# A change to a kernel

A Trainium2 kernel in raw Bass. Each change is traced through the code before it is run; then its result is given, and at the end why.

## The inputs

From the reference program:

~~~python
kernel_name = 'mk_macaron_d2_jaxref_r8_c2bab6'
~~~

The reference program's inputs, by name, type and shape:

~~~text
L0_attn_x: float32 [4, 1024, 128]
L0_attn_qkv_w: float32 [384, 128]
L0_attn_qkv_b: float32 [384]
L0_attn_proj_w: float32 [128, 128]
L0_attn_proj_b: float32 [128]
L0_ffn_W_r: float32 [128, 128]
L0_ffn_W_k: float32 [128, 128]
L0_ffn_W_v: float32 [128, 128]
L0_ffn_mu_r: float32 [128]
L0_ffn_mu_k: float32 [128]
L1_attn_Wq: float32 [128, 128]
L1_attn_bq: float32 [128]
L1_attn_Wk: float32 [128, 128]
L1_attn_bk: float32 [128]
L1_attn_Wv: float32 [128, 128]
L1_attn_bv: float32 [128]
L1_attn_Wo: float32 [128, 128]
L1_attn_bo: float32 [128]
L1_ffn_norm_scale: float32 [128]
L1_ffn_w_router: float32 [8, 128]
L1_ffn_w_up: float32 [8, 512, 128]
L1_ffn_w_down: float32 [8, 128, 256]
~~~

## The kernel

This version passes the check below. Parts that the changes do not touch are left out, as marked.

~~~python
from contextlib import ExitStack
import numpy as np
import concourse.bass as bass
from concourse import mybir
F32 = mybir.dt.float32
BF16 = mybir.dt.bfloat16
I32 = mybir.dt.int32
U32 = mybir.dt.uint32
ALU = mybir.AluOpType
ACT_FN = mybir.ActivationFunctionType
AX_X = mybir.AxisListType.X
P = 128
BATCH, SEQ, DIM = 4, 1024, 128
TOKENS = BATCH * SEQ
TILES = TOKENS // P
TPB = SEQ // P
BANK = 512
TPG = BANK // P
GROUPS = TILES // TPG
HEADS, HD = 16, 8
VW = HD + 1
EXPERTS, TOPK, HIDDEN = 8, 2, 256
LN_EPS, RMS_EPS = 1e-5, 1e-6
GUESS = float(0x5F3759DF)
HALVES = 2
HALF = TILES // HALVES
HALF_GROUPS = GROUPS // HALVES
# ... lines 28 to 30 left out
SLOT_TILES = HALF * TOPK + EXPERTS - 1
SLOTS = SLOT_TILES * P
UNIT = 2
UNITS = (SLOT_TILES + UNIT - 1) // UNIT
NG, NB, AHEAD, RING = 4, 2, 3, 8
# ... lines 36 to 46 left out
PAIRS = HEADS // 2
HPG = 4
HEAD_GROUPS = HEADS // HPG
# ... lines 50 to 62 left out
L_LAG, L_START, NQ, NS, NST = HEAD_GROUPS, 1, 3, 8, 3
# ... lines 64 to 71 left out
        self.count, self.use, self.after, self.count_at = [0] * 8, {}, {}, {}
    def fill(self, key, bank):
        self.use[key] = (bank, self.count[bank])
# ... lines 75 to 77 left out
        self.after[stage] = list(self.count)
def attention_queries(b):
    yield OTHER, ("norm", b, 0)
    for half in range(HALVES):
# ... lines 82 to 93 left out
    for half in range(HALVES):
# ... lines 95 to 150 left out
def side_mixes(first, last):
    out = []
    for j in range(first, last, 2):
        out += after_each_other(side_mix(j), side_mix(j + 1), 2)
    return out
def after_each_other(first, second, lag):
    first, second = list(first), list(second)
    out = first[:lag]
    first = first[lag:]
    while first or second:
        out += first[:1] + second[:1]
        first, second = first[1:], second[1:]
    return out
def route_part(r, part, tiles):
    g = range(part * HALF_GROUPS // 2, (part + 1) * HALF_GROUPS // 2)
# ... lines 166 to 171 left out
def route_slots(r):
    for c in range(TOPK):
# ... lines 174 to 179 left out
def transfers(kind, r):
    return [(kind, r, at, c) for at in range(HALF) for c in range(TOPK)]
def plan_start(k):
# ... lines 183 to 185 left out
    side = [(kind, g) for kinds in (("mn",), ("mt",), ("mk", "mr"), ("mv",), ("ms",)) for g in (2, 3) for kind in kinds]
    later = [("x_stats", g) for g in range(4, GROUPS)]
    for _, piece in attention_queries(0):
        k.start.append(piece)
        if piece[0] == "norms" and later:
            k.start.append(later.pop(0))
        elif piece[0] == "split":
            k.start.append(side.pop(0))
# ... lines 194 to 197 left out
    for piece in k.start:
        if piece[0] in MIX_BANKS:
            k.banks.fill((piece[0], 0, piece[1]), MIX_BANKS.index(piece[0]) + 4 * (piece[1] == 1))
        elif key := bank_key(piece):
            k.banks.fill(key, 4 + ring % 4)
            ring += 1
    k.banks.end("start")
def plan_attention(k):
    k.true_after = {}
    works, k.a_plan, k.a_sums = [], [], []
    begin = {0: [list(attention_queries(1)) + list(attention_maxima(1))]}
    for b in range(2, BATCH):
        mixed = ("factors", b * TPB, (b + 1) * TPB)
        begin.setdefault(FIRST_AT[b], []).append(side_mixes(2 * b - FIRST_MIXES, 2 * b - FIRST_MIXES + 2) + [(OTHER, mixed)])
    done, next_batch = set(), 2
    for b in range(1, BATCH):
        begin.setdefault(STEPS_PER_BATCH * (b - 1) + A_LAG + 1, []).append(list(attention_values(b)))
    scatters = []
    for n in range(len(A_STEPS) + A_LAG):
# ... lines 217 to 222 left out
        if b < BATCH and {("max", b - 1), ("val", b - 1, 1, 1), ("factors", b * TPB, (b + 1) * TPB)} <= done:
            begin.setdefault(n + 1, []).append(list(attention_queries(b)) + list(attention_maxima(b)))
            next_batch += 1
        for piece in out:
            if piece[0] == "stats" and piece[2] == HALVES - 1:
                b = piece[1]
                mix = [(OTHER, ("factors", b * TPB, (b + 1) * TPB))]
                mix += side_mixes(FIRST_MIXES + 2 * b, FIRST_MIXES + 2 * b + 2)
                begin.setdefault(n + 1, []).append(mix)
        if ("ms", FIRST_MIXES + HALF_GROUPS - 1) in out:
            routes = list(route_part(0, 0, HALF)) + list(route_part(0, 1, 0)) + list(route_slots(0))
# ... lines 234 to 240 stand in the diff
        if n >= A_LAG and A_STEPS[n - A_LAG][3] == TPB - 1:
            sums = A_STEPS[n - A_LAG][:3]
            works.insert(0, list(attention_divide(*sums)))
        k.a_plan.append(out)
        k.a_sums.append(sums)
    k.a_left = works
    assert [work[0][1] for work in works] == [("div", BATCH - 1, HEAD_GROUPS - 1, HALVES - 1)] and not scatters, (works, scatters)
    order = [piece for out in k.a_plan for piece in out]
    for b in range(1, BATCH):
        assert any(("max", b) in out for out in k.a_plan[:STEPS_PER_BATCH * b])
# ... lines 251 to 253 left out
    for piece in [p for out in k.a_plan for p in out]:
        if key := bank_key(piece):
            k.banks.fill(key, AUX)
# ... lines 257 to 264 left out
    if piece[0] in MIX_BANKS:
        return (piece[0], 1, piece[1])
    if piece[0] in ("xt", "norms", "bound", "max", "div", "turn", "proj"):
        return piece
    if piece[0] in ("lxt", "lz", "lv", "lkt", "lstate", "ldiv", "lturn", "lproj", "rext", "rscore", "rcount"):
        return piece
    return None
def plan_linear(k):
    works, k.l_plan, k.l_sums = [], [], []
    first, second = k.l_more, list(linear_prepare(1))
# ... lines 275 to 289 stand in the diff
    def fill(pieces):
        nonlocal ring
        for piece in pieces:
            if key := bank_key(piece):
                k.banks.fill(key, (6, 7)[ring % 2])
                ring += 1
    fill(k.l_first)
    for n in range(len(L_STEPS) + L_LAG):
        before, state, sums = [], None, None
        if n < len(L_STEPS):
            g, c, gr = L_STEPS[n]
            if (c, gr) == (L_START, 0):
# ... lines 302 to 305 left out
                if g + 2 < GROUPS:
                    ahead = list(linear_prepare(g + 2))
                    works.append(ahead)
                    before.append(("lnorm", g + 2))
# ... lines 310 to 320 left out
        if n >= L_LAG and L_STEPS[n - L_LAG][2] == HEAD_GROUPS - 1:
            sums = (n - L_LAG) // HEAD_GROUPS
            works.insert(0, list(linear_finish(sums)))
        extra = later.get(n, []) + scatters[:1]
        scatters = scatters[1:]
        if routes:
            extra.append(routes.pop(0)[1])
        if ("lstats", HALF_GROUPS - 1) in out:
            routes += list(route_part(2, 0, HALF)) + list(route_part(2, 1, 0)) + list(route_slots(2))
        if ("lstats", HALF_GROUPS + 1) in out:
            routes += list(route_part(3, 0, TPB))
        if ("rplace", 2) in extra:
            scatters = transfers("scat", 2)
        fill(extra)
        k.l_plan.append((before, state, out, extra))
        k.l_sums.append(sums)
    k.l_left = [piece for work in works for _, piece in work] + [piece for _, piece in routes] + scatters
# ... lines 338 to 340 left out
def plan_loop(k, r):
    slots = [[] for _ in range(2 * (UNITS + 3))]
    for g in range(HALF_GROUPS):
        slots[5 + 2 * g].append(("keep", r, g))
    works = []
    if r == 0:
        works = k.a_left + [[(OTHER, ("factors", TILES - TPB, TILES - TPG))] + list(side_mix(SIDE_MIXES - 2))]
# ... lines 348 to 375 stand in the diff
        assert order.index(("mx", SIDE_MIXES - 1)) > max(order.index((kind, SIDE_MIXES - 2)) for kind in ("mk", "mr"))
    assert not works and (r != 2 or ("rweight", 3) in [piece for one in slots for piece in one])
    plan = [(slots[2 * u], slots[2 * u + 1]) for u in range(UNITS + 3)]
    k.e_plan[r] = plan
    for u in range(UNITS + 3):
        first, second = plan[u]
        if u < UNITS:
            k.banks.fill(("egt", r, u), 0)
        for piece in first:
            if key := bank_key(piece):
                k.banks.fill(key, SIDE_BANK)
        if 0 <= u - 1 < UNITS:
            for i in range(unit_width(u - 1)):
                k.banks.fill(("eup", r, u - 1, i), 2 + 2 * ((u - 1) % 2) + i)
        for piece in second:
            if key := bank_key(piece):
                k.banks.fill(key, SIDE_BANK)
        if 0 <= u - 2 < UNITS:
            k.banks.fill(("eht", r, u - 2), 6)
        if 0 <= u - 3 < UNITS:
            k.banks.fill(("edown", r, u - 3), 7)
def all_banks_free(E, k, stage):
    for bank in range(8):
# ... lines 399 to 432 left out
def dve_norm_factors(V, k, tiles=slice(0, TILES)):
    var = k.var[:, tiles]
    dve_need(V, k, k.moments_done)
    dve_then(V, k, V.tensor_scalar(var, k.moments[:, tiles, 1], LN_EPS, None, ALU.add))
    k.factors_done = dve_inverse_root(V, k, k.rstd[:, tiles], var, k.bits[:, tiles], k.part[:, tiles], k.fix[:, tiles])
# ... lines 438 to 444 left out
def pe_turn_group(T, k, key, source):
    bank, n = k.use[key]
# ... lines 447 to 451 left out
def sp_load(S, k, t):
    tiles = t["x"].rearrange("(n p) c -> p n c", p=P)
    for g in range(GROUPS):
        at = slice(g * TPG, (g + 1) * TPG)
# ... lines 456 to 466 left out
def pool_load(G, k):
    G.memset(k.ones_f[:, :], 1.0)
    G.memset(k.zeros[:, :], 0.0)
    pair = float(np.frombuffer(np.array([0x3F80, 0x3F80], np.uint16).tobytes(), np.float32)[0])
# ... lines 471 to 484 left out
    b, at = g // 2, (g % 2) * BANK
    bank, n = k.use[kind, 0, g]
# ... lines 487 to 535 left out
        bank, n = k.use[kind, 0, g]
# ... lines 537 to 540 left out
        bank, n = k.use[kind, 0, g]
# ... lines 542 to 552 left out
        b, at = g // 2, (g % 2) * BANK
        bank, n = k.use[kind, 0, g]
# ... lines 555 to 557 left out
        bank, n = k.use[kind, 0, g]
# ... lines 559 to 561 left out
        bank, n = k.use[kind, 0, g]
# ... lines 563 to 568 left out
        bank, n = k.use["mv", 0, g]
# ... lines 570 to 574 left out
def pe_side_mix(T, k):
    d, w = k.mix, k.const["mix_w"]
    def side(piece):
        kind, j = piece[0], piece[1] if len(piece) > 1 else None
        if kind not in MIX_BANKS:
            return
        key = (kind, 1, j)
        bank, n = k.use[key]
        if kind == "mt":
            T.wait_ge(k.mix_xn, FIRST_MIXES + j + 1)
            pe_turn_group(T, k, key, lambda i: side_areas(k, j)[0][:, i, :])
            return
        if n:
            T.wait_ge(k.free[bank], n)
        if kind == "mk":
            T.wait_ge(k.mix_inputs, j + 1)
            T.matmul(k.ps[:, bank, :], w[:, 1, :], d.mixed_k, start=True, stop=True).then_inc(k.full[bank], 1)
        elif kind == "mr":
            T.wait_ge(k.mix_inputs, j + 1)
            for i in range(TPG):
                instruction = T.matmul(k.ps[:, bank, i * P:(i + 1) * P], d.mixed_r[:, i * P:(i + 1) * P], w[:, 0, :],
                                       start=True, stop=True)
            instruction.then_inc(k.full[bank], 1)
        elif kind == "mv":
            T.wait_ge(k.mix_act, FIRST_MIXES + j + 1)
            for i in range(TPG):
                instruction = T.matmul(k.ps[:, bank, i * P:(i + 1) * P], side_areas(k, j)[1][:, i * P:(i + 1) * P], w[:, 2, :],
                                       start=True, stop=True)
            instruction.then_inc(k.full[bank], 1)
# ... lines 604 to 606 left out
    def side(piece):
        kind, j = piece[0], piece[1] if len(piece) > 1 else None
        if kind == "factors":
            dve_norm_factors(V, k, slice(piece[1], piece[2]))
        if kind not in ("mn", "mt", "mx", "mk", "mv", "ms"):
            return
        at = (j % 2) * BANK
        xt = d.xt[:, j // 2 % 2, :]
        bank, n = k.use.get((kind, 1, j), (None, None))
        if kind == "mn":
            dve_normalise(V, k, side_group(j), side_areas(k, j)[0], k.mix_xn)
        elif kind == "mt":
            V.wait_ge(k.full[bank], n + 1)
            V.tensor_copy(xt[:, 1 + at:1 + at + BANK], k.ps[:, bank, :]).then_inc(k.free[bank], 1)
        elif kind == "mx":
            V.wait_ge(k.mix_diff, j + 1)
            if j:
                r_bank, r_n = k.use["mr", 1, j - 1]
                V.wait_ge(k.full[r_bank], r_n + 1)
            V.scalar_tensor_tensor(d.mixed_k, d.difference, mus[:, 1:2], xt[:, at:at + BANK], ALU.mult, ALU.add)
            V.scalar_tensor_tensor(d.mixed_r[:, :], d.difference, mus[:, 0:1], xt[:, at:at + BANK], ALU.mult,
                                   ALU.add).then_inc(k.mix_inputs, 1)
        elif kind == "mk":
            V.wait_ge(k.full[bank], n + 1)
            V.tensor_scalar(side_areas(k, j)[1], k.ps[:, bank, :], 0.0, 0.5, ALU.max, ALU.mult).then_inc(k.free[bank], 1)
        elif kind == "mv":
            V.wait_ge(k.full[bank], n + 1)
            V.scalar_tensor_tensor(side_areas(k, j)[3], side_areas(k, j)[2], 1.0, k.ps[:, bank, :], ALU.add,
                                   ALU.mult).then_inc(k.free[bank], 1)
        elif kind == "ms":
            V.wait_ge(k.mix_added, FIRST_MIXES + j + 1)
            dve_statistics(V, k, side_group(j))
# ... lines 639 to 641 left out
    def side(piece):
        if piece[0] == "mr":
            j = piece[1]
            bank, n = k.use["mr", 1, j]
            A.wait_ge(k.full[bank], n + 1)
            A.activation(side_areas(k, j)[2], k.ps[:, bank, :], ACT_FN.Tanh, scale=0.5).then_inc(k.free[bank], 1)
# ... lines 648 to 650 left out
    def side(piece):
        kind, j = piece[0], piece[1] if len(piece) > 1 else None
        if kind == "md":
            at = (j % 2) * BANK
            xt = d.xt[:, j // 2 % 2, :]
            bank, n = k.use["mt", 1, j]
            G.wait_ge(k.free[bank], n + 1)
            G.tensor_tensor(d.difference, xt[:, 1 + at:1 + at + BANK], xt[:, at:at + BANK],
                            ALU.subtract).then_inc(k.mix_diff, 1)
        elif kind == "mk":
            bank, n = k.use["mk", 1, j]
            G.wait_ge(k.free[bank], n + 1)
            act = side_areas(k, j)[1]
            G.tensor_tensor(act, act, act, ALU.mult).then_inc(k.mix_act, 1)
        elif kind == "mv":
            bank, n = k.use["mv", 1, j]
            G.wait_ge(k.free[bank], n + 1)
            g = side_group(j)
            xg = k.x[:, g * TPG:(g + 1) * TPG, :].rearrange("p t c -> p (t c)")
            G.tensor_tensor(xg, xg, side_areas(k, j)[3], ALU.add).then_inc(k.mix_added, 1)
# ... lines 671 to 752 left out
    side = pe_attention_side(T, k)
    for piece in k.start:
# ... lines 755 to 758 left out
def pe_attention(T, k):
    d = k.attn
    side = pe_attention_side(T, k)
    T.wait_ge(k.a_filled, 1)
    def scores(n, b, group, half, kt):
# ... lines 764 to 766 left out
        for e in range(2):
            i = 2 * n + e
            if i >= 3:
                T.wait_ge(k.a_exp, i - 2)
            pair = 2 * group + e
# ... lines 772 to 776 left out
    def weighted_sums(n, b, group, half, kt):
        T.wait_ge(k.a_exp, 2 * n + 2)
# ... lines 779 to 795 left out
        for piece in k.a_plan[n]:
# ... lines 797 to 808 left out
    for i, (pair, qt, s, half) in enumerate(TRUE_TURNS):
# ... lines 810 to 818 left out
    for i, (pair, qt, s, half) in enumerate(TRUE_TURNS):
# ... lines 820 to 831 left out
        bank, n = k.use.get(bank_key(piece), (None, None))
# ... lines 833 to 944 left out
    side = dve_attention_side(V, k)
    for piece in k.start:
# ... lines 947 to 953 left out
def dve_attention(V, k):
    d = k.attn
    side = dve_attention_side(V, k)
# ... lines 957 to 960 left out
    for n in range(len(A_STEPS) + A_LAG):
        for piece in k.a_plan[n]:
# ... lines 963 to 972 left out
    for piece in k.start:
# ... lines 974 to 988 left out
def act_attention(A, k):
# ... lines 990 to 993 left out
    for n in range(len(A_STEPS) + A_LAG):
        for e in range(2 if n < len(A_STEPS) else 0):
# ... lines 996 to 998 left out
            A.activation(d.probs[:, n % A_PROBS, 2 * e * BANK:2 * (e + 1) * BANK],
                         k.ps[:, banks[0]:banks[1] + 1, :].rearrange("p a n -> p (a n)"), ACT_FN.Exp,
                         scale=HD ** -0.5).then_inc(k.a_exp, 1)
        for piece in k.a_plan[n]:
# ... lines 1003 to 1008 left out
def act_blanks(A, k):
    d = k.attn
    A.wait_ge(k.pool_filled, 1)
    for n in range(2):
        for s in range(2):
            half = slice(s * STACK + 32, (s + 1) * STACK)
            rows = d.stack[n][half, 1, :, :].rearrange("p r t -> p (r t)").bitcast(F32)
            A.activation(rows, k.pair[half, 0:1].broadcast_to([32, PAIRS * SEQ // 2]), ACT_FN.Copy).then_inc(k.a_blank, 1)
def pool_attention_side(G, k):
    d = k.attn
    def side(piece):
        kind, b = piece[0], piece[1] if len(piece) > 1 else None
        if kind == "rot" and piece[3] == piece[4] == 1:
            i = piece[2]
            bank, n = k.use[piece[:4]]
            G.wait_ge(k.free[bank], n + 1)
            if 4 * b + i >= 2:
                G.wait_ge(k.a_parts, 4 * b + i - 1)
            G.tensor_tensor(d.roped[:, i % 2, :], d.t_cos[:, :], d.t_sin[:, :], ALU.add).then_inc(k.a_roped, 1)
        elif kind == "proj":
            g = HALVES * b + piece[2]
            bank, n = k.use[piece]
            G.wait_ge(k.free[bank], n + 1)
            xg = k.x[:, g * TPG:(g + 1) * TPG, :]
            bias = k.const["attn_rows"][:, 1, :][:, None, :].broadcast_to([P, TPG, DIM])
            G.tensor_tensor(xg, xg, bias, ALU.add).then_inc(k.a_added, 1)
    return side
def pool_start(G, k):
    side = pool_attention_side(G, k)
    for piece in k.start:
        pool_mix(G, k, piece)
        side(piece)
def pool_attention(G, k):
    side = pool_attention_side(G, k)
# ... lines 1043 to 1052 stand in the diff
def sp_attention(S, k, expert_w):
    d = k.attn
    def write_parts(b, i):
        qk, half = divmod(i, HALVES)
        done = k.a_parts_out[i % 2]
# ... lines 1058 to 1065 left out
    def stack_parts(b, qk):
        for row, slot in enumerate(ROW_SLOTS[qk]):
            for s in range(2):
                source = k.dram["parts"][b % 2, qk, s, slot:slot + 2].rearrange("k (d r) t -> (k d) (r t)", r=PAIRS)
                rows = slice(s * STACK + 16 * row, s * STACK + 16 * (row + 1))
# ... lines 1071 to 1073 left out
    for b in range(BATCH):
        for i in range(4):
            qk, half = divmod(i, HALVES)
# ... lines 1077 to 1086 left out
        bank, n = k.use["max", b]
# ... lines 1088 to 1096 left out
    for slots in k.dram["slots"]:
        S.dma_start(slots.rearrange("(n p) c -> p n c", p=P), zero).then_inc(k.slots_zero, 16)
# ... lines 1099 to 1102 left out
def pe_route(T, k):
    d = k.moe
    def side(piece):
        kind, r = piece[0], piece[1] if len(piece) > 1 else 0
        if kind == "rext":
            g = piece[2]
            T.wait_ge(k.e_xr, HALF_GROUPS * r + g + 1)
            pe_turn_group(T, k, piece, lambda i: d.xr[:, r % 2, g * TPG + i, :])
        elif kind == "rscore":
            g = piece[2]
            x_bank, x_n = k.use["rext", r, g]
            T.wait_ge(k.free[x_bank], x_n + 1)
            if (r, g) == (0, 0):
                T.wait_ge(k.router_ready, 1)
            bank, n = k.use[piece]
            if n:
                T.wait_ge(k.free[bank], n)
            for i in range(TPG):
                instruction = T.matmul(k.ps[:, bank, i * EXPERTS:(i + 1) * EXPERTS], d.xrt[:, g % 2, i * P:(i + 1) * P],
                                       k.router[:, :], start=True, stop=True)
            instruction.then_inc(k.full[bank], 1)
        elif kind == "rcount":
            bank, n = k.use[piece]
            T.wait_ge(k.e_both, r + 1)
            if n:
                T.wait_ge(k.free[bank], n)
            flat = d.both[:, :, :].rearrange("p t e -> p (t e)")
            T.matmul(k.ps[:, bank, 0:ROUTES], k.before[:, :], flat, start=True, stop=True)
            T.matmul(k.ps[:, bank, ROUTES:2 * ROUTES], k.ones_bf[:, :], flat, start=True,
                     stop=True).then_inc(k.full[bank], 1)
    return side
def dve_route(V, k):
# ... lines 1135 to 1140 left out
    def side(piece):
        kind, r = piece[0], piece[1] if len(piece) > 1 else 0
        half, s = r % 2, r % 2
        bank, n = k.use.get(piece, (None, None))
# ... lines 1145 to 1155 left out
        elif kind == "rnorm":
            if r >= 2 and piece[2] == 0:
                V.wait_ge(k.e_scattered[half], 16 * HALF * TOPK * (r // 2))
# ... lines 1159 to 1169 left out
        elif kind == "rtop":
# ... lines 1171 to 1173 left out
            if c == 0:
                last, last_n = k.use["rscore", r, HALF_GROUPS - 1]
                V.wait_ge(k.free[last], last_n + 1)
            then(V.tensor_reduce(d.top[:, c, :], source[:, :, :], AX_X, ALU.max))
            then(V.tensor_tensor(d.key[:, :, :], source[:, :, :], bc(d.top[:, c, :]), ALU.is_equal))
            then(V.tensor_tensor(d.key[:, :, :], d.key[:, :, :], rev, ALU.mult))
            then(V.tensor_reduce(d.pick[:, :], d.key[:, :, :], AX_X, ALU.max))
# ... lines 1181 to 1195 left out
        elif kind == "rscan":
            bank, n = k.use["rcount", r]
            then(V.tensor_tensor(d.count[:, :], d.running[:, :, HALF - 1], d.base[:, :, 0], ALU.subtract))
# ... lines 1199 to 1202 left out
            then(V.tensor_tensor(d.first[:, :], d.ends[:, :], d.tiles[:, :], ALU.subtract))
            then(V.tensor_scalar(d.first[:, :], d.first[:, :], float(P), None, ALU.mult))
            then(V.tensor_tensor(d.first[:, :], d.first[:, :], d.base[:, :, 0], ALU.subtract))
            then(V.tensor_tensor(d.base[:, :, :], d.base[:, :, :], d.first[:, :, None].broadcast_to([P, EXPERTS, HALF]),
# ... lines 1207 to 1210 left out
        elif kind == "rplace":
            for c in range(TOPK):
                then(V.tensor_tensor(d.key[:, :, :], d.place[:, :, :], d.hot[c][:, :, :], ALU.mult))
                then(V.tensor_reduce(d.slot_f[:, :, c], d.key[:, :, :], AX_X, ALU.add))
# ... lines 1215 to 1233 left out
        elif kind == "cadd":
            at = piece[2]
            t = half * HALF + at
            dve_need(V, k, k.weights_done)
            V.wait_ge(k.e_back[at % RING], 16 * TOPK * (HALF // RING * r + at // RING + 1))
            then(V.scalar_tensor_tensor(k.x[:, t, :], k.back[:, at % RING, 0, :], d.weight[:, s, at, 0:1], k.x[:, t, :],
                                        ALU.mult, ALU.add))
            V.scalar_tensor_tensor(k.x[:, t, :], k.back[:, at % RING, 1, :], d.weight[:, s, at, 1:2], k.x[:, t, :],
                                   ALU.mult, ALU.add).then_inc(k.e_merged, 1)
        elif kind == "cstat":
            g = piece[2]
# ... lines 1245 to 1251 stand in the diff
    def side(piece):
        kind, r = piece[0], piece[1] if len(piece) > 1 else 0
        half, s = r % 2, r % 2
        bank, n = k.use.get(piece, (None, None))
        if kind == "rext":
            g = piece[2]
            A.wait_ge(k.full[bank], n + 1)
            A.activation(d.xrt[:, g % 2, :], k.ps[:, bank, :], ACT_FN.Copy).then_inc(k.free[bank], 1)
        elif kind == "rweight":
            A.wait_ge(k.e_gap, r + 1)
            if r in BY_EXP:
                A.activation(d.gap[:, :], d.gap[:, :], ACT_FN.Exp).then_inc(k.e_gap_act, 1)
            else:
                A.activation(d.gap[:, :], d.gap[:, :], ACT_FN.Tanh, scale=0.5).then_inc(k.e_gap_act, 1)
        elif kind == "keep":
            g = piece[2]
            A.wait_ge(k.e_xr, HALF_GROUPS * (r + 1))
            for at in range(g * TPG, (g + 1) * TPG):
                t = half * HALF + at
                instruction = A.activation(k.x[:, t, :], k.x[:, t, :], ACT_FN.Identity, scale=d.keep[:, s, 0, at:at + 1],
                                           bias=d.keep[:, s, 1, at:at + 1])
            instruction.then_inc(k.e_kept, 1)
    return side
def pool_route(G, k):
    d = k.moe
    def side(piece):
        kind, r = piece[0], piece[1] if len(piece) > 1 else 0
        half, s = r % 2, r % 2
        if kind == "scat":
            at, c = piece[2:]
            if (at, c) == (0, 0):
                G.wait_ge(k.e_slots, r + 1)
                G.wait_ge(k.slots_zero, 16 * HALVES)
                if r >= 2:
                    for u in range(NG):
                        G.wait_ge(k.e_gather[u], 16 * UNITS // NG * (r - 1))
            if c == 0 and at % TPG == 0:
                G.wait_ge(k.e_xr, HALF_GROUPS * r + at // TPG + 1)
            G.indirect_dma_start(out=k.dram["slots"][half],
                                 out_offset=bass.IndirectOffsetOnAxis(ap=d.slot[:, s, at, c:c + 1], axis=0),
                                 in_=d.xr[:, s, at, :], in_offset=None).then_inc(k.e_scattered[half], 16)
        elif kind == "gath":
            at, c = piece[2:]
            if (at, c) == (0, 0):
                for u in range(NG):
                    G.wait_ge(k.e_store[u], 16 * UNITS // NG * (r + 1))
            if c == 0 and HALF * r + at >= RING:
                G.wait_ge(k.e_merged, HALF * r + at - RING + 1)
            G.indirect_dma_start(out=k.back[:, at % RING, c, :], out_offset=None, in_=k.dram["results"][half],
                                 in_offset=bass.IndirectOffsetOnAxis(ap=d.slot[:, s, at, c:c + 1], axis=0)
                                 ).then_inc(k.e_back[at % RING], 16)
    return side
def sp_route(S, k, result):
    def side(piece):
        kind, r = piece[0], piece[1] if len(piece) > 1 else 0
        if kind == "out":
            half, g = r % 2, piece[2]
            at = slice((half * HALF_GROUPS + g) * TPG, (half * HALF_GROUPS + g + 1) * TPG)
            S.wait_ge(k.e_merged, HALF * r + (g + 1) * TPG)
            S.dma_start(result[:, at, :], k.x[:, at, :]).then_inc(k.result_out, 16)
# ... lines 1312 to 1314 left out
    V.tensor_copy(k.before[:, :], k.const["before"][:, :])
    V.tensor_scalar(k.router[:, :], k.const["router"][:, :], k.const["norm_scale"][:, 0:1], None,
                    ALU.mult).then_inc(k.router_ready, 1)
def pe_loop(T, k, r):
    d = k.loop
    sides = (pe_route(T, k), pe_side_mix(T, k), pe_linear_side(T, k), pe_attention_side(T, k))
    def side(piece):
        for one in sides:
            one(piece)
# ... lines 1324 to 1327 left out
    def turn(u):
        bank, n = k.use["egt", r, u]
        T.wait_ge(k.e_gather[u % NG], 16 * loads_through(r, u))
        if n:
            T.wait_ge(k.free[bank], n)
        for i in range(unit_width(u)):
            instruction = T.transpose(k.ps[:, bank, i * P:(i + 1) * P], k.moe.gathered[:, u % NG, i, :], k.ident[:, :])
# ... lines 1335 to 1345 left out
        bank, n = k.use["eht", r, u]
# ... lines 1347 to 1355 left out
    def down(u):
        h_bank, h_n = k.use["eht", r, u]
        bank, n = k.use["edown", r, u]
# ... lines 1359 to 1362 left out
        if loads_through(r, u) > 1:
            T.wait_ge(k.e_store[u % NG], 16 * (loads_through(r, u) - 1))
# ... lines 1365 to 1370 left out
    for u in range(UNITS + 3):
        first, second = k.e_plan[r][u]
        if u < UNITS:
# ... lines 1374 to 1377 left out
        for piece in first:
            side(piece)
        if 0 <= u - 1 < UNITS:
            up(u - 1)
        for piece in second:
            side(piece)
        if 0 <= u - 2 < UNITS:
            turn_hidden(u - 2)
        if 0 <= u - 3 < UNITS:
            down(u - 3)
def loads_through(r, u):
    return UNITS // NG * r + u // NG + 1
def dve_loop(V, k, r):
    d = k.loop
    sides = (dve_route(V, k), dve_side_mix(V, k), dve_linear_side(V, k), dve_attention_side(V, k))
    def side(piece):
        for one in sides:
            one(piece)
    def turn(u):
        bank, n = k.use["egt", r, u]
# ... lines 1398 to 1401 left out
    def hidden(u):
        V.wait_ge(k.e_silu, SLOT_TILES * r + u * UNIT + unit_width(u))
        for i in range(unit_width(u)):
            bank, n = k.use["eup", r, u, i]
            V.tensor_tensor(d.h[:, u % NB, i, :], k.ps[:, bank, 0:HIDDEN], d.silu[:, u % NB, i, :],
                            ALU.mult).then_inc(k.free[bank], 1)
    for u in range(UNITS + 3):
        first, second = k.e_plan[r][u]
        if u < UNITS:
            turn(u)
        for piece in first:
            side(piece)
        if 0 <= u - 1 < UNITS:
            hidden(u - 1)
        for piece in second:
            side(piece)
def act_loop(A, k, r):
    d = k.loop
    sides = (act_route(A, k), act_side_mix(A, k), act_linear_side(A, k))
    def side(piece):
        for one in sides:
            one(piece)
    def silu(u):
        for i in range(unit_width(u)):
            bank, n = k.use["eup", r, u, i]
# ... lines 1427 to 1429 left out
        bank, n = k.use["eht", r, u]
# ... lines 1431 to 1434 left out
    def down(u):
        bank, n = k.use["edown", r, u]
        A.wait_ge(k.full[bank], n + 1)
        width = unit_width(u)
        A.activation(d.y[:, u % NG, 0:width, :].rearrange("p i c -> p (i c)"), k.ps[:, bank, 0:width * DIM],
                     ACT_FN.Copy).then_inc(k.free[bank], 1)
    for u in range(UNITS + 3):
        first, second = k.e_plan[r][u]
        for piece in first:
            side(piece)
        if 0 <= u - 1 < UNITS:
            silu(u - 1)
        for piece in second:
            side(piece)
        if 0 <= u - 2 < UNITS:
# ... lines 1450 to 1463 stand in the diff
    slots, results = (k.dram[name][r % 2].rearrange("(n p) c -> p n c", p=P) for name in ("slots", "results"))
    def load(u):
        if loads_through(r, u) > 1:
            before = ("egt", r, u - NG) if u >= NG else ("egt", r - 1, u + UNITS - NG)
            bank, n = k.use[before]
            S.wait_ge(k.full[bank], n + 1)
        S.dma_start(k.moe.gathered[:, u % NG, 0:unit_width(u), :],
                    slots[:, u * UNIT:u * UNIT + unit_width(u), :]).then_inc(k.e_gather[u % NG], 16)
    def store(u):
        bank, n = k.use["edown", r, u]
        S.wait_ge(k.free[bank], n + 1)
        S.dma_start(results[:, u * UNIT:u * UNIT + unit_width(u), :],
                    d.y[:, u % NG, 0:unit_width(u), :]).then_inc(k.e_store[u % NG], 16)
    S.wait_ge(k.e_scattered[r % 2], 16 * HALF * TOPK * (r // 2 + 1))
    if r == 0:
        S.wait_ge(k.mix_added, FIRST_MIXES + SIDE_MIXES - 2)
    if r >= 2:
        for s in range(RING):
            S.wait_ge(k.e_back[s], 16 * TOPK * HALF // RING * (r - 1))
    for u in range(AHEAD):
        load(u)
    for u in range(UNITS + 3):
        first, second = k.e_plan[r][u]
        if u + AHEAD < UNITS:
            load(u + AHEAD)
        for piece in first:
            side(piece)
        if 0 <= u - 3 < UNITS:
            store(u - 3)
        for piece in second:
# ... lines 1494 to 1498 left out
def pe_take(T, k, key):
    bank, n = k.use[key]
# ... lines 1501 to 1503 left out
def pe_linear_side(T, k):
    d, w = k.lin, k.const["lin_w"]
    def take(key):
        return pe_take(T, k, key)
    def side(piece):
# ... lines 1509 to 1527 left out
        elif kind == "lstate":
            gg, c = divmod(g, TPG)
            bank = take(piece)
            for key in (("lkt", gg), ("lv", gg)) if c == 0 else ():
                t_bank, t_n = k.use[key]
                T.wait_ge(k.free[t_bank], t_n + 1)
            for gr in range(HEAD_GROUPS):
                rows, heads = slice(32 * gr, 32 * (gr + 1)), slice(gr * HPG, (gr + 1) * HPG)
                instruction = T.matmul(k.ps[rows, bank, 0:HPG * VW], d.k_tok[:, gg % NQ, c, rows],
                                       d.v[:, gg % NQ, c, heads, :].rearrange("p h c -> p (h c)"), start=True, stop=True)
            instruction.then_inc(k.full[bank], 1)
        elif kind == "ldiv":
            u, first = g, g % TPB == 0
            gg, c = divmod(u, TPG)
            bank = take(piece)
            if not first:
                T.wait_ge(k.l_state, states_before(u))
                T.matmul(k.ps[:, bank, 0:HEADS * VW], d.q[:, gg % NQ, c * P:(c + 1) * P],
                         d.state[:, u % NST, :, :].rearrange("p h c -> p (h c)"), start=True,
                         stop=False).then_inc(k.l_inter, 1)
            T.wait_ge(k.l_sums_out, u + 1)
            for gr in range(HEAD_GROUPS):
                instruction = T.matmul(k.ps[:, bank, gr * HPG * VW:(gr + 1) * HPG * VW],
                                       d.sums[:, u % 2, gr * P:(gr + 1) * P], k.const["head_rows"][:, :],
                                       start=first, stop=first or gr == HEAD_GROUPS - 1)
# ... lines 1553 to 1566 left out
def pe_linear(T, k):
    d = k.lin
    side = pe_linear_side(T, k)
    def take(key):
        return pe_take(T, k, key)
    def scores(n, g, c):
# ... lines 1573 to 1576 left out
        tokens = slice(c * P, (c + 1) * P)
        for gr in range(HEAD_GROUPS):
            bank = take(("lscore", n + gr))
            if gr % 2:
                T.matmul(k.ps[:, bank, :], d.hide[:, :], d.later[:, :, :].rearrange("p j t -> p (j t)"), start=True,
                         stop=False)
        for gr in range(HEAD_GROUPS):
            rows = slice(32 * gr, 32 * (gr + 1))
# ... lines 1585 to 1587 left out
    def weighted_sums(n, g, c, gr):
# ... lines 1589 to 1598 left out
        instruction.then_inc(k.l_av, 1)
# ... lines 1600 to 1602 left out
    for piece in k.l_first:
        side(piece)
    for n in range(len(L_STEPS) + L_LAG):
        before, state, after, extra = k.l_plan[n]
        for piece in before:
# ... lines 1608 to 1612 left out
        for piece in after:
            side(piece)
        for piece in extra:
            route(piece)
        if n >= L_LAG:
            weighted_sums(n - L_LAG, *L_STEPS[n - L_LAG])
    for piece in k.l_left:
# ... lines 1620 to 1626 left out
        bank, n = k.use.get(bank_key(piece), (None, None))
# ... lines 1628 to 1686 left out
    side = dve_linear_side(V, k)
    for bank in L_OUT:
# ... lines 1689 to 1694 left out
    for piece in k.l_first:
        side(piece)
    for n in range(len(L_STEPS) + L_LAG):
        before, state, after, extra = k.l_plan[n]
        for piece in before:
# ... lines 1700 to 1708 left out
        for piece in after:
            side(piece)
        for piece in extra:
            route(piece)
    for piece in k.l_left:
        side(piece)
        route(piece)
def act_linear_side(A, k):
    d = k.lin
    def side(piece):
        kind, g = piece[0], piece[1] if len(piece) > 1 else None
        bank, n = k.use.get(bank_key(piece), (None, None))
# ... lines 1721 to 1731 left out
        elif kind == "lexp":
# ... lines 1733 to 1737 left out
        elif kind == "lln":
# ... lines 1739 to 1754 left out
def act_linear(A, k):
    d = k.lin
    side, route = act_linear_side(A, k), act_route(A, k)
    A.wait_ge(k.l_v_one, 1)
    for piece in k.l_first:
        side(piece)
    for n in range(len(L_STEPS) + L_LAG):
        before, _, after, extra = k.l_plan[n]
        for piece in before:
# ... lines 1764 to 1768 left out
        for piece in after:
            side(piece)
        for piece in extra:
            route(piece)
        if k.l_sums[n] is not None:
            u = k.l_sums[n]
            A.wait_ge(k.l_av, HEAD_GROUPS * (u + 1))
            A.activation(d.sums[:, u % 2, :], k.ps[:, L_OUT[u % 2], :], ACT_FN.Copy).then_inc(k.l_sums_out, 1)
    for piece in k.l_left:
# ... lines 1778 to 1781 left out
    def side(piece):
        kind, g = piece[0], piece[1] if len(piece) > 1 else None
        if kind == "lmask" and piece[2] == 0:
            j = HPG - 1
            G.wait_ge(k.l_q, g + 1)
            G.tensor_scalar(d.qz[:, g % NQ, :, j, :], d.q[:, g % NQ, :].rearrange("p (t c) -> p t c", t=TPG),
                            k.const["head_in_four"][:, j:j + 1], None, ALU.mult).then_inc(k.l_masked[1], 1)
        elif kind == "lproj":
            bank, n = k.use[piece]
            G.wait_ge(k.free[bank], n + 1)
            xg = k.x[:, g * TPG:(g + 1) * TPG, :]
            G.tensor_tensor(xg, xg, k.const["lin_rows"][:, 1, :][:, None, :].broadcast_to([P, TPG, DIM]),
                            ALU.add).then_inc(k.l_added, 1)
        elif kind == "lstate":
            u = g
            bank, n = k.use[piece]
            G.wait_ge(k.free[bank], n + 1)
            total = d.total[:, u % NST, :].rearrange("p (j c) -> p j c", j=HPG)[:, None, :, :].broadcast_to([P, HEAD_GROUPS, HPG, VW])
            G.tensor_tensor(d.state[:, (u + 1) % NST, :, :].rearrange("p (g j) c -> p g j c", j=HPG), total,
                            k.const["own_block"][:, :].rearrange("p (g j c) -> p g j c", g=HEAD_GROUPS, j=HPG),
                            ALU.mult).then_inc(k.l_state, 1)
    return side
def pool_linear(G, k):
    side, route = pool_linear_side(G, k), pool_route(G, k)
    for piece in k.l_first:
        side(piece)
        route(piece)
    for n in range(len(L_STEPS) + L_LAG):
        before, state, after, extra = k.l_plan[n]
# ... lines 1811 to 1816 stand in the diff
        route(piece)
class Stage:
    def __init__(self, nc, ctx, name):
        self.nc, self.ctx, self.name = nc, ctx, name
    def sbuf(self, name, shape, dtype=F32):
        return self.ctx.enter_context(self.nc.sbuf_tensor(f"{self.name}_{name}", shape, dtype))
# ... lines 1823 to 1832 left out
def mix_areas(k):
# ... lines 1834 to 1840 left out
    m.side = [[gathered[:, 0, :], gathered[:, 1, :], xrt[:, 0, :], xrt[:, 1, :]], [k.room[i][:, 0, :] for i in range(4)]]
    for own in m.side:
        own[0] = own[0].rearrange("p (t c) -> p t c", t=TPG)
# ... lines 1844 to 1867 left out
def experts_buffers(nc, ctx):
    d = Stage(nc, ctx, "moe")
    N8, N2, E8 = [P, HALF, EXPERTS], [P, HALF, TOPK], [P, EXPERTS, HALF]
    d.root_var, d.root, d.root_part, d.root_fix = (d.sbuf(n, [P, 2, HALF]) for n in ("root_var", "root", "root_part", "root_fix"))
    d.root_bits = d.sbuf("root_bits", [P, 2, HALF], I32)
    d.keep = d.sbuf("keep", [P, HALVES, 2, HALF])
    d.xr, d.xrt = d.sbuf("xr", [P, HALVES, HALF, DIM]), d.sbuf("xrt", [P, 2, BANK])
    d.score, d.key, d.scored2 = (d.sbuf(n, N8) for n in ("score", "key", "scored2"))
    d.hot = [d.sbuf(n, N8) for n in ("hot1", "hot2")]
    d.top, d.pick, d.gap = d.sbuf("top", [P, 2, HALF]), d.sbuf("pick", [P, HALF]), d.sbuf("gap", [P, HALF])
    d.weight, d.both = d.sbuf("weight", [P, HALVES, HALF, TOPK]), d.sbuf("both", N8, BF16)
    d.total, d.running, d.base = (d.sbuf(n, E8) for n in ("total", "running", "base"))
    d.count, d.tiles, d.first, d.ends = (d.sbuf(n, [P, EXPERTS]) for n in ("count", "tiles", "first", "ends"))
    d.count_i = d.sbuf("count_i", [P, EXPERTS], I32)
    d.place, d.slot_f = d.sbuf("place", N8), d.sbuf("slot_f", N2)
    d.slot = d.sbuf("slot", [P, HALVES, HALF, TOPK], U32)
    d.ended, d.expert = d.sbuf("ended", [P, SLOT_TILES, EXPERTS]), d.sbuf("expert", [P, SLOT_TILES])
    d.offsets = d.sbuf("offsets", [P, HALVES, SLOT_TILES], I32)
    d.gathered = d.sbuf("gathered", [P, NG, UNIT, DIM])
# ... lines 1887 to 1905 left out
    d.hide, d.later = d.sbuf("hide", [P, P], BF16), d.sbuf("later", [P, HPG, P], BF16)
# ... lines 1907 to 1916 left out
def macaron_kernel(nc, t):
    k = Kernel()
    with ExitStack() as ctx:
        def sbuf(name, shape, dtype=F32):
            return ctx.enter_context(nc.sbuf_tensor(name, shape, dtype))
        def signal(name):
            return ctx.enter_context(nc.semaphore(name))
# ... lines 1924 to 1931 left out
        k.before, k.ones_bf, k.same_head = (sbuf(n, [P, P], BF16) for n in ("before_bf", "ones_bf", "same_head_bf"))
        k.pair = sbuf("pair", [P, 1])
# ... lines 1934 to 1942 left out
        with ExitStack() as early:
            k.cos, k.sin = (k.moe.xr[:, 0, i * TPB:(i + 1) * TPB, :].rearrange("p t c -> p (t c)") for i in range(2))
            k.attn = attention_buffers(nc, early, k)
            k.stack.append(early.enter_context(nc.sbuf_tensor("stack1", [P, 2, PAIRS, SEQ], BF16)))
        with ExitStack() as late:
            k.lin = linear_buffers(nc, late, k)
            k.loop = loop_buffers(nc, late, k.lin.scores, k.lin.heads_out)
            k.back = late.enter_context(nc.sbuf_tensor("moe_back", [P, RING, TOPK, DIM], F32))
        mix_areas(k)
        k.dram = {
            "parts": nc.dram_tensor("qk_parts", [2, 2, 2, SLOT_COUNT, STACK, SEQ], BF16, kind="Internal").ap(),
            "maxima": nc.dram_tensor("row_maxima", [BATCH, 2, P, P], BF16, kind="Internal").ap(),
            "slots": [nc.dram_tensor(f"slots{h}", [SLOTS, DIM], F32, kind="Internal").ap() for h in range(HALVES)],
            "results": [nc.dram_tensor(f"results{h}", [SLOTS, DIM], F32, kind="Internal").ap() for h in range(HALVES)],
        }
        k.free, k.full = signals("bank_free", 8), signals("bank_full", 8)
        k.dve_step, k.dve_steps, k.dve_waited = signal("dve_step"), 0, 0
# ... lines 1960 to 1967 left out
        k.a_filled, k.a_xn, k.a_square, k.a_kof, k.a_shift, k.a_sums_out, k.a_exp, k.a_score, k.a_pv = (
# ... lines 1969 to 1974 left out
        k.e_xr, k.e_both, k.e_gap, k.e_gap_act, k.e_slots, k.e_offsets, k.e_silu, k.e_kept, k.e_merged = (
            signal("e_" + n) for n in ("xr", "both", "gap", "gap_act", "slots", "offsets", "silu", "kept", "merged"))
        k.e_gather, k.e_store, k.e_back = signals("e_gather", NG), signals("e_store", NG), signals("e_back", RING)
        k.e_scattered, k.slots_zero, k.result_out = signals("e_scattered", HALVES), signal("slots_zero"), signal("result_out")
        k.l_xn, k.l_k, k.l_q, k.l_inter, k.l_state, k.l_av, k.l_sums_out, k.l_zero_out, k.l_v_one = (
# ... lines 1980 to 1983 left out
        k.use = k.banks.use
        plan_start(k)
        plan_attention(k)
        k.e_plan = {}
        plan_loop(k, 0)
        plan_loop(k, 1)
        k.banks.end("loop1")
# ... lines 1991 to 1999 stand in the diff
            def _(T):
                pe_start(T, k)
                pe_attention(T, k)
                for r in range(ROUNDS):
                    pe_loop(T, k, r)
# ... lines 2005 to 2007 left out
            def _(V):
# ... lines 2009 to 2017 left out
                for piece in k.e_last:
# ... lines 2019 to 2030 left out
            def _(G):
# ... lines 2032 to 2043 left out
                for piece in k.e_last:
                    route(piece)
            @block.sync
            def _(S):
# ... lines 2048 to 2052 left out
                for piece in k.e_last:
# ... lines 2054 to 2058 left out
def constants():
# ... lines 2060 to 2067 left out
    own = (head[:, None] == ar(HEADS)[None, :]).astype(np.float32)
    f = np.float32
    return {
# ... lines 2071 to 2076 left out
        "own_block": np.repeat(own, HD + 1, axis=1).astype(f),
# ... lines 2078 to 2119 left out
~~~

## The check

Each version is built for the chip and then run in the instruction-level simulator with its race detector on. The run must end, and the outputs must be finite and agree with the reference within bounds. A version can fail by a data race, a semaphore race, a deadlock, NaN or inf, wrong values, a read of memory that it has not written, or a refusal by the build. The simulator fills memory that was never written with NaN and refuses most reads of bytes that still belong to an earlier tile. The race detector takes semaphore waits and drains, with what follows from them, as order. Queue order serves between TensorE's matmuls and transposes, except in the row-tile case below; on another engine it does not order a compute instruction's write after an earlier compute instruction's read, whatever the distance. It also counts as data races, when nothing orders them, two engines on one PSUM bank and 32-partition quadrant, reads included; two matmuls from different row tiles of one tiling mode into one bank and quadrant; and two Pool instructions in which different Q7 cores both read or both write the same 16 partitions, the cores being counted from each operand's start partition. A wait on an engine's compute instruction covers its earlier compute instructions. Most reads of SBUF or PSUM bytes last written under another tensor's name are refused, padding included.

## Change 1, to the kernel above

~~~diff
--- before.py
+++ after.py
@@ -234,7 +234,7 @@
             begin.setdefault(n + 1, []).append(routes)
         if ("ms", SIDE_MIXES - 3) in out:
             begin.setdefault(n + 1, []).append(list(route_part(1, 0, TPB)))
-        if scatters:
+        if scatters and n % 2 == 0:
             out.append(scatters.pop(0))
         if ("rplace", 0) in out:
             scatters = transfers("scat", 0)
@@ -275,15 +275,23 @@
     k.l_first = []
     for i in range(max(len(first), len(second))):
         k.l_first += [piece for _, piece in first[i:i + 1] + second[i:i + 1]]
-    gathers = transfers("gath", 1)
-    k.l_first = k.l_first[:4] + [piece for i, own in enumerate(k.l_first[4:]) for piece in [own] + gathers[i:i + 1]]
-    gathers = gathers[len([piece for piece in k.l_first if piece[0] == "gath"]):]
-    later = {n: [piece] for n, piece in enumerate(gathers)}
-    for at in range(HALF):
-        later.setdefault(3 + 2 * at, []).append(("cadd", 1, at))
-    for g in range(HALF_GROUPS):
-        later.setdefault(4 + 2 * (g * TPG + TPG - 1), []).append(("cstat", 1, g))
-    later.setdefault(5 + 2 * (HALF - 1), []).append(("lfac", 1))
+    gathers = transfers("gath", 0)[UNITS:] + transfers("gath", 1)
+    early = TPG * TOPK * (UNITS // (TPG * TOPK) + 1) - UNITS
+    k.l_first = k.l_first[:4] + gathers[:early] + k.l_first[4:]
+    gathers = gathers[early:]
+    later = {}
+    for i in range(UNITS // TOPK, HALF * HALVES):
+        r, at = divmod(i, HALF)
+        pair = gathers[TOPK * (i - (UNITS + early) // TOPK):][:TOPK] if i >= (UNITS + early) // TOPK else []
+        n = 0
+        for j, piece in enumerate(pair):
+            n = 9 * (TOPK * (i - (UNITS + early) // TOPK) + j) // 5
+            later.setdefault(n, []).append(piece)
+            n += 4
+        later.setdefault(n, []).append(("cadd", r, at))
+        if at % TPG == TPG - 1:
+            later.setdefault(n + 1, []).append(("cstat", r, at // TPG))
+            later.setdefault(n + 2, []).append(("lfac", r, at // TPG))
     routes, scatters = [], []
     ahead = None
     ring = 0
@@ -348,28 +356,32 @@
     elif r == 2:
         works = [list(route_part(3, 1, TPB)) + list(route_slots(3))]
     else:
-        slots[0].extend(transfers("gath", r - 1))
-        for at in range(HALF):
-            n = 6 + at * 3 // 2
+        for u, piece in enumerate(transfers("gath", r - 1)[:UNITS]):
+            slots[2 * u].append(piece)
+        for at in range(UNITS // TOPK):
+            n = 4 * at + 5
             slots[n].append(("cadd", r - 1, at))
             if at % TPG == TPG - 1:
                 slots[n + 1].append(("cstat" if r == 1 else "out", r - 1, at // TPG))
+                if r == 1:
+                    slots[n + 2].append(("lfac", 0, at // TPG))
+                    slots[n + 3].append(("lnorm", at // TPG))
         if r == 1:
-            slots[8 + HALF * 3 // 2].append(("lfac", 0))
             k.l_more = sorted(linear_prepare(0), key=lambda one: one[1][0] not in ("lxt", "lz", "lv"))
+    scatters = []
     for n, out in enumerate(slots):
         if r == 0 or r == 2:
             out += turn_of(works, 4)
+            out += scatters if n == len(slots) - 1 else scatters[:1]
+            scatters = scatters[1:]
             if ("stats", BATCH - 1, HALVES - 1) in out:
                 works.insert(1, [(OTHER, ("factors", TILES - TPG, TILES))] + list(side_mix(SIDE_MIXES - 1)))
             if ("ms", SIDE_MIXES - 1) in out:
                 works.append(list(route_part(1, 1, TPB)) + list(route_slots(1)))
             if ("rplace", r + 1) in out:
-                out += transfers("scat", r + 1)
-        elif r == 1 and n > 8 + HALF * 3 // 2:
-            if ("lnorm", 0) not in [piece for one in slots for piece in one]:
-                out += [("lnorm", 0), ("lnorm", 1)]
-            elif k.l_more[0][1][0] not in ("lexp", "lln") or n >= 2 * (UNITS + 1):
+                scatters = transfers("scat", r + 1)
+        elif r == 1 and ("lnorm", 0) in [piece for one in slots[:n] for piece in one]:
+            if k.l_more[0][1][0] not in ("lexp", "lln") or n >= 2 * (UNITS + 1):
                 out.append(k.l_more.pop(0)[1])
     if r == 0:
         order = [piece for out in slots for piece in out]
@@ -1043,10 +1055,12 @@
     mix, route = pool_side_mix(G, k), pool_route(G, k)
     all_loaded(G, k)
     attention_loaded(G, k)
-    for pieces in k.a_plan:
+    for n, pieces in enumerate(k.a_plan):
         for piece in pieces:
             side(piece)
             mix(piece)
+            if piece[0] == "scat":
+                G.wait_ge(k.a_exp, 2 * n)
             route(piece)
 def parts_out(b, i):
     return b * sum(PARTS_OUT) + (PARTS_OUT[0] if i >= HALVES else 0)
@@ -1245,7 +1259,8 @@
             V.wait_ge(k.e_merged, HALF * r + (g + 1) * TPG)
             dve_statistics(V, k, half * HALF_GROUPS + g)
         elif kind == "lfac":
-            dve_norm_factors(V, k, slice(half * HALF, (half + 1) * HALF))
+            first = half * HALF + piece[2] * TPG
+            dve_norm_factors(V, k, slice(first, first + TPG))
     return side
 def act_route(A, k):
     d = k.moe
@@ -1450,14 +1465,22 @@
             turn_hidden(u - 2)
         if 0 <= u - 3 < UNITS:
             down(u - 3)
+def pool_follow(G, k, r, u, second):
+    key = ("eup", r, u - 1, 0) if second else ("egt", r, u)
+    if key in k.use:
+        bank, n = k.use[key]
+        G.wait_ge(k.full[bank], n + 1)
 def pool_loop(G, k, r):
     sides = (pool_route(G, k), pool_side_mix(G, k), pool_linear_side(G, k), pool_attention_side(G, k))
     def side(piece):
         for one in sides:
             one(piece)
-    for first, second in k.e_plan[r]:
-        for piece in first + second:
-            side(piece)
+    for u, plan in enumerate(k.e_plan[r]):
+        for second, pieces in enumerate(plan):
+            for piece in pieces:
+                if piece[0] in ("gath", "scat"):
+                    pool_follow(G, k, r, u, second)
+                side(piece)
 def sp_loop(S, k, r, result):
     d = k.loop
     side = sp_route(S, k, result)
@@ -1811,6 +1834,8 @@
         for piece in before + ([state] if state else []) + after:
             side(piece)
         for piece in extra:
+            if piece[0] in ("gath", "scat") and n > L_LAG + 1:
+                G.wait_ge(k.l_av, n - L_LAG - 1)
             route(piece)
     for piece in k.l_left:
         side(piece)
@@ -1991,9 +2016,11 @@
         plan_linear(k)
         plan_loop(k, 2)
         plan_loop(k, 3)
-        k.e_last = [(("gath", 3, at, c)) for at in range(HALF) for c in range(TOPK)]
-        k.e_last += [piece for at in range(HALF)
-                     for piece in [("cadd", 3, at)] + ([("out", 3, at // TPG)] if at % TPG == TPG - 1 else [])]
+        left = range(UNITS // TOPK, HALF * HALVES)
+        k.e_last = [("gath", HALVES + i // HALF, i % HALF, c) for i in left for c in range(TOPK)]
+        for i in left:
+            r, at = HALVES + i // HALF, i % HALF
+            k.e_last += [("cadd", r, at)] + ([("out", r, at // TPG)] if at % TPG == TPG - 1 else [])
         result = t["out"].rearrange("(n p) c -> p n c", p=P)
         with nc.Block() as block:
             @block.tensor
~~~

### Trace

1. Hunks, in order.
- plan_attention: round-0 scatters issue only at even steps.
- plan_linear: the gathers left from round 0 join round 1's. `later` is rebuilt, with lfac per group.
- plan_loop: for r 1 and 3, 20 gathers are spread over slots. For r 0 and 2, scatters go one per slot. l_more starts earlier.
- pool_attention: a wait on a_exp before each scat.
- dve_route: lfac covers 4 tiles.
- pool_follow: waits on full[bank] before gath or scat.
- pool_linear: a wait on l_av.
- e_last: now covers round-2 leftovers and round 3.

2. Constants: TILES 32, TPG 4, HALF 16, SLOT_TILES 16·2+7 = 39, UNITS 20, RING 8. Slots per loop number 46, indices 0 to 45.

3. Attention scatters. 32 transfers at even steps need about 64 steps. `assert ... and not scatters` refuses the build if they do not fit. A_STEPS appears to be 4 batches × 4 head groups × 2 halves × 8 kt = 256. Routing starts after ms of mix FIRST_MIXES+3, the second batch's post-attention mix on the likely value of FIRST_MIXES, so somewhat past step 128. If rplace lands by about 190 there is room. The exact step depends on left-out lines, so it is noted as unproven.

4. Can `G.wait_ge(k.a_exp, 2 * n)` hang? Act increments a_exp twice per step, so after step n-1 the count is 2n. Exps of step n-1 precede ACT's pieces of that step and depend only on pieces of earlier steps, which Pool has already passed. For n = 256 the value is 512, the full total; only a scatter at n ≥ 258 would exceed it. By step 3 the scatters are expected to be over by then.

5. Loop 1 gathers. `for u, piece in enumerate(transfers("gath", r - 1)[:UNITS])` gives tiles 0..9, with tile at in slots 4at and 4at+2. cadd is at 4at+5: at=0 → gathers in 0 and 2, cadd 5; at=9 → 36 and 38, cadd 41. Gather at=8 (slot 32) waits e_merged ≥ 1, and cadd 0 stands at 5. at=9 waits 2. Ring slots 0 and 1 are reused only after their merge, closed by `G.wait_ge(k.e_merged, HALF * r + at - RING + 1)`.

6. Does cadd on k.x race ACT's keep of the previous round? No e_kept wait is visible in cadd. The first gather waits e_store ≥ 80. A store waits free[edown], which ACT's `down` raises after its keep instructions in slots 5 to 11. Pool's wait precedes every later gather it issues, and cadd waits e_back. The chain orders them.

7. pool_follow. At u=0 second the key is ("eup", r, -1, 0), absent, so nothing waits. At u=7 first it waits full of egt 7, raised by PE's turn(7). At u=22 neither key exists. full[bank] is raised by PE alone, in order, so n+1 denotes one increment. Cycle check in loop 3: cadd 3 is in slot 17 (u=8 second) and needs the gather in slot 14, which waits for egt 7. PE reaches u=7 before DVE's u=8 matters. SP's out at slot 18 (u=9) has already loaded unit 12. No cycle appears.

8. Loops 0 and 2: `out += scatters if n == len(slots) - 1 else scatters[:1]`, while `scatters = transfers("scat", r + 1)` is set later in the iteration. With rplace in slot 45 the list would be dropped, but roff and rweight would still stand in works, and `assert not works` refuses the build. With rplace in slot m < 45, slots m+1..44 take one each and slot 45 takes the rest. The works of loop 0 (last division, two mixes, half a route and route_slots) have to end earlier than 45; turn_of is left out. Loop 2's works are far shorter. Landing exactly on 45 is a narrow case.

9. Linear plan. gathers = 12 + 32 = 44; early = 8·3 − 20 = 4 (tiles 10, 11), which leaves 40. The threshold index is 12.
- i=10, 11: pair empty, cadd at n=0; cstat at 1, lfac(0,2) at 2.
- i=12: gathers at 0 and 1, cadd at 5.
- i=15: last gather 9·7//5 = 12, cadd 16, cstat 17, lfac 18.
- i=31: last gather 9·39//5 = 70, cadd 74, cstat 75, lfac 76.
L_STEPS seems to be 128 long, so all fit.

10. Is each rstd group ready before its lnorm? lnorm g+2 goes out at (c, gr) = (1, 0), step 16g+4. lnorm 2 at 4 against lfac 2; lnorm 3 at 20 against 18; lnorm 4 at 36 against tile 19: 27+4+2 = 33; lnorm 5 at 52 against 47; lnorm 6 at 68 against 61; lnorm 7 at 84 against 76. Every one holds. In loop 1, lfac is in slot 19 with lnorm 0 in 20, and lfac in 35 with lnorm 1 in 36. `slice(first, first + TPG)` matches three-field lfac pieces at both sites.

11. Ring in the linear stage: i=18 waits e_merged ≥ 11, met by cadd 10 at n=0. i=31 gathers from n=68 and needs cadd 23, at 45. cadds stay in tile order, so e_merged counts mean tiles. `wait_ge(k.l_av, n - L_LAG - 1)` at n=70 asks 65; PE has issued 66 sums before step 70. No circle follows.

12. Overwrites. Loop 2 stores to results[0] wait e_back ≥ 64, all of round 0. Could round 1 increments satisfy that early? A round-1 gather on a ring slot is issued only after that slot's merge, so 64 is unambiguous. Loop 3 waits 128: gath r=2 at=0 needs e_merged ≥ 25, so ring slot 0 is at 128 first. weight and slot of half 0 are rewritten by route 2 only after lstats 3, later than the last round-0 cadd at n=16.

13. l_more now pops from slot 21, where earlier code started at 34. `k.l_more[0]` would fail if the list emptied. The sorted prefix lxt, lz, lv pops, then lexp or lln holds until slot 42, leaving four pops. The loop's shared buffers are scores and heads_out; the passing plan ran the same prefix while hidden units were still in flight. The buffers those pieces write are left out. Banks are refilled by the planner in plan order, which every engine walks.

14. e_last: left = 10..31 maps to rounds 2 and 3. First gather (2,10) waits e_merged ≥ 35, and loop 3 gave 42. (3,0) waits e_store ≥ 320, all four loops. out runs at tiles 11 and 15 of round 2 and four times in round 3; with two in loop 3 that is 8 groups.

15. Weighing. No certain fault is found. Possible ones are the scatter room in step 3 and the slot-45 drop in step 8 (each a refusal), both resting on left-out piece counts. The riskiest new access is lnorm after a per-group factor, closed by lfac at n+2 ahead of each lnorm. The forecast is a pass.

Verdict before the run: it passes the check (chance of passing: 77 in 100).

### Result

The version failed with a data race.

~~~text
RaceCondition: Single-core race (core 0)
WRITE(lin_heads_out) without proper synchronization with prior op READ(lin_heads_out) that updates e_store0 to 160, but this WRITE only waited on e_store0 >= 144. The prior op is SDMA packets on HWDGE queue of SP (qSPDynamicHW) engines 0,1,2,3,4,5,6,7,8,9,10,11,12,13,14,15 (#209 on engine 0).
Prior Instruction I-22973 :  SP DMACopy wait:S[bank_free7]>=194 out=[dt.float32@results1_set+524288:[[128, 128], [16384, 2], [1, 128]]] in=[dt.float32@lin_heads_out_set:[[1024, 128], [128, 2], [1, 128]]] queue=qSPDynamicHW mode=Copy oob_is_err=True cce_op=AluOpType.bypass single_packet=False ant_dge_precooked=True  update:S[e_store0]+=16
Current Instruction I-17682 : DVE TensorTensor wait:S[dve_step]>=474 out=[dt.float32@lin_heads_out_set:[[1024, 128], [1, 128]]] in=[dt.float32@ps_set+3584:[[4096, 128], [9, 16], [1, 8]], dt.float32@lin_inv_set:[[32, 128], [1, 16], [0, 8]]] op=AluOpType.mult  update:S[bank_free7]++1
~~~

## Trying a fix

I-22973 is SP's `store(16)` of round 1 (offset 524288 = 16·32768), reading `d.y`, which lies in `lin_heads_out`; it brings e_store0 to 16·10 = 160. I-17682 is DVE's write there, likely in `ldiv`. DVE's order reaches only 144, the value of PE's wait before `down(16)`, 16·(10-1). Previously `cadd` (1, 0) at n=3 waited on a gather behind Pool's waits for all round-1 stores. The new `later` puts that `cadd` at 9·9//5 + 4 = 20, while the first sums come at n = L_LAG + 3 = 7. The repair can order all four slots' last stores before DVE's linear writes. A DVE wait at the entry of `dve_linear` does so and leaves the new gather spacing alone. Other rounds keep PE's e_store wait.

~~~diff
--- before.py
+++ after.py
@@ -1709,4 +1709,6 @@
     d = k.lin
     side = dve_linear_side(V, k)
+    for u in range(NG):
+        V.wait_ge(k.e_store[u], 16 * UNITS // NG * HALVES)
     for bank in L_OUT:
         V.wait_ge(k.free[bank], k.banks.after["loop1"][bank])
~~~

Each wait asks 16·20//4·2 = 160, the whole of rounds 0 and 1, so every store's read of `lin_heads_out` precedes DVE's linear writes. Those stores need only pieces of loop 1, which DVE has passed by then, so no circle arises. Round-2 increments follow DVE's later work. The remaining risk is a second access that the late `cadd` used to order, such as another engine writing a shared buffer in left-out lines. Chance of passing: 77 in 100.

The patched version passed the check.

The pass bears out that loop 1's stores were not ordered before DVE's linear writes; the patched version was not run on a chip. The patch is a real order and keeps the new gather spacing. It orders more than needed: DVE waits before `k.l_first` too, giving up the overlap of the last stores with DVE's preparation. The first division, in left-out lines of DVE's side, is likely a later place. That the write is `ldiv` stays likely.

## Why change 1 failed

A tile that a DMA reads may be overwritten by a compute engine only in an order that follows from a wait or drain that shows that DMA complete, such as a wait on its full completion count, made by that engine or by one it is ordered after. The sharing comes from `k.loop = loop_buffers(nc, late, k.lin.scores, k.lin.heads_out)`. A chip is exposed too: the DMA page of the Trainium skill says only the full completion count shows that a DMA has landed. An overwrite before SP's read would put wrong rows in results1 (not run).

The trace in hindsight. Step 13 went wrong. It named "scores and heads_out" as shared, then closed on "the passing plan ran the same prefix while hidden units were still in flight", and did not ask which wait separates the last stores from the first linear write. Step 11 asked about the ring of gathered rows and the wait on `l_av`, and step 12 about the DRAM results and the weight and slot tiles; neither asked about `lin_heads_out`. Step 15 then called lnorm the riskiest new access and forecast a pass.

Step 1 noted the rebuilt `later` but did not list the order carried by the removed lines. `gathers = transfers("gath", 0)[UNITS:] + transfers("gath", 1)` together with `if (at, c) == (0, 0):` shows that Pool's e_store wait for round 1 now sits at step 14, a number that step 9's own formula gives.

The recounted numbers of steps 5, 9, 11, 12 and 14 hold. The doubts of steps 3 and 8 did not come about: the build went through, and the patched version, which leaves those plans alone, runs to the end.

To carry over. When a change delays or reorders a DMA issue, list the semaphore waits that stood before it and find every buffer, aliased ones included, whose reuse relied on them. Here a gather's `e_store` wait also guarded the store's SBUF source.
